# A change to a kernel

A Trainium2 kernel in raw Bass. Each change is traced through the code before it is run; then its result is given, and at the end why.

## The inputs

From the reference program:

~~~python
kernel_name = 'mk_seq_preln_d1_jaxref_r8_a8c573'
_drawn_inputs = setup_inputs
def setup_inputs(seed: int=0):
    np.random.seed(seed)
    _w = jnp.asarray
    def _L0_attn_setup():
        import jax, jax.numpy as jnp
        import numpy as np
        B, T, E, H = (2, 256, 128, 16)
        D = E // H
        key = jax.random.key(seed)
        k = jax.random.split(key, 6)
        return {'x': jax.random.normal(k[0], (B, T, E), dtype=jnp.float32), 'w_att_val': jax.random.normal(k[1], (H, D, D), dtype=jnp.float32) * (6.0 / D) ** 0.5, 'wv_w': jax.random.normal(k[2], (E, E), dtype=jnp.float32) * E ** (-0.5), 'wv_b': jnp.zeros((E,), dtype=jnp.float32), 'out_w': jax.random.normal(k[3], (E, E), dtype=jnp.float32) * E ** (-0.5), 'out_b': jnp.zeros((E,), dtype=jnp.float32)}
    _L0_attn_in = _L0_attn_setup()
    def _L0_ffn_setup():
        import jax, jax.numpy as jnp
        import numpy as np
        B, T, C, E, K, CAP, H = (8, 256, 128, 8, 2, 512, 512)
        key = jax.random.key(seed)
        ks = jax.random.split(key, 6)
        s = 0.02
        return {'x': jax.random.normal(ks[0], (B, T, C), jnp.float32), 'rw1': s * jax.random.normal(ks[1], (C, H), jnp.float32), 'rb1': jnp.zeros((H,), jnp.float32), 'rw2': s * jax.random.normal(ks[2], (H, E), jnp.float32), 'rb2': jnp.zeros((E,), jnp.float32), 'ew1': s * jax.random.normal(ks[3], (E, C, H), jnp.float32), 'eb1': jnp.zeros((E, H), jnp.float32), 'ew2': s * jax.random.normal(ks[4], (E, H, C), jnp.float32), 'eb2': jnp.zeros((E, C), jnp.float32)}
    _L0_ffn_in = _L0_ffn_setup()
    _d = {'L0_attn_x': _L0_attn_in['x'], 'L0_attn_w_att_val': _L0_attn_in['w_att_val'], 'L0_attn_wv_w': _L0_attn_in['wv_w'], 'L0_attn_wv_b': _L0_attn_in['wv_b'], 'L0_attn_out_w': _L0_attn_in['out_w'], 'L0_attn_out_b': _L0_attn_in['out_b'], 'L0_ffn_rw1': _L0_ffn_in['rw1'], 'L0_ffn_rb1': _L0_ffn_in['rb1'], 'L0_ffn_rw2': _L0_ffn_in['rw2'], 'L0_ffn_rb2': _L0_ffn_in['rb2'], 'L0_ffn_ew1': _L0_ffn_in['ew1'], 'L0_ffn_eb1': _L0_ffn_in['eb1'], 'L0_ffn_ew2': _L0_ffn_in['ew2'], 'L0_ffn_eb2': _L0_ffn_in['eb2']}
    _x0 = _d['L0_attn_x']
    _d['L0_attn_x'] = jax.random.normal(jax.random.fold_in(jax.random.key(seed), 1), (8, 512, 128), dtype=_x0.dtype)
    del _x0
    return _d
def setup_inputs(seed=0):
    import zlib
    import numpy as np
    out = dict(_drawn_inputs(seed))
    spreads = {'L0_attn_wv_b': (0.0, 0.1),
     'L0_attn_out_b': (0.0, 0.1),
     'L0_ffn_rb1': (0.0, 0.1),
     'L0_ffn_rb2': (0.0, 0.1),
     'L0_ffn_eb1': (0.0, 0.757),
     'L0_ffn_eb2': (0.0, 0.1)}
    factors = {'L0_ffn_ew1': 2.693}
    for name, (base, spread) in spreads.items():
        noise = np.random.default_rng([zlib.crc32(name.encode()), seed]).standard_normal(out[name].shape)
        drawn = base * np.exp(spread * noise) if base else spread * noise
        out[name] = jnp.asarray(drawn.astype(out[name].dtype))
    for name, factor in factors.items():
        out[name] = (out[name] * factor).astype(out[name].dtype)
    return out
~~~

## The kernel

This version passes the check below. Parts that the changes do not touch are left out, as marked.

~~~python
from contextlib import ExitStack
import concourse.bass as bass
from concourse import mybir
F32 = mybir.dt.float32
BF16 = mybir.dt.bfloat16
I32 = mybir.dt.int32
U32 = mybir.dt.uint32
ALU = mybir.AluOpType
ACT = mybir.ActivationFunctionType
AXIS = mybir.AxisListType
P = 128
NB, T, C = 8, 512, 128
NH, D = 16, 8
TT = T // P
HG = 4
GB = NH // HG
NG = NB * GB
STACK = 64
PARTS = 6
MROW = PARTS * D
NE, CAP, HID = 8, 512, 512
HC = HID // P
NTOK = NB * T
REC = C + 2
SCALE = float(D) ** -0.5
EPS = 1e-5
DROPPED = float(1 << 20)
SLOTS = 8
UNITS = HG * TT
BUSY = (0,)
BANK_PLAIN, BANK_ACC, BANK_SHARED = 3, 5, 6
SHARED = [
    (0, 0, "kT", 2, 0, 0), (0, 2, "qT", 2, 0, 0), (0, 3, "avT", -1, 0, 0), (0, 4, "oT", -1, 1, 0),
    (0, 5, "out", -1, 1, 0), (0, 6, "mT", 1, 0, 0), (0, 7, "zT", 1, 1, 0),
    (1, 0, "kT", 2, 0, 0), (1, 1, "qv", 1, 2, 0), (1, 2, "qT", 2, 0, 0), (1, 3, "avT", -1, 0, 0),
    (1, 4, "qv", 1, 2, 1), (1, 4, "yT", -1, 1, 0), (1, 5, "hid", -1, 4, 0), (1, 6, "mT", 1, 0, 0),
    (1, 7, "hid", -1, 4, 1),
    (2, 0, "kT", 2, 0, 0), (2, 0, "hid", -1, 4, 2), (2, 1, "hid", -1, 4, 3), (2, 2, "qT", 2, 0, 0),
    (2, 3, "avT", -1, 0, 0), (2, 4, "logT", -1, 1, 0), (2, 5, "logit", -1, 1, 0), (2, 6, "mT", 1, 0, 0),
    (3, 0, "kT", 2, 0, 0), (3, 2, "qT", 2, 0, 0), (3, 3, "avT", -1, 0, 0), (3, 4, "rank", -1, 1, 0),
    (3, 6, "mT", 1, 0, 0),
]
USES = ("kT", "qT", "mT", "avT", "oT", "zT", "qv", "out", "yT", "hid", "logT", "logit", "rank")
def live(i, n):
    return not isinstance(i, int) or 0 <= i < n
def need(eng, sem, count):
    if not isinstance(count, int) or count > 0:
        eng.wait_ge(sem, count)
def use_index(b, use):
    g, _, _, off, per, _ = use
    return b + off if per else GB * b + g + off
def use_exists(b, use):
    return live(use_index(b, use), NB if use[4] else NG)
def use_count(b, use):
    i = use_index(b, use)
    return i * use[4] + use[5] + 1 if use[4] else i + 1
def use_before(b, k):
    for back in range(4):
        for n in reversed(range(k if back == 0 else len(SHARED))):
            if use_exists(b - back, SHARED[n]) and use_bank(b - back, n) == use_bank(b, k):
                return SHARED[n][2], use_count(b - back, SHARED[n])
    return None
def use_bank(b, k):
    name, o = SHARED[k][2], SHARED[k][5]
    if isinstance(b, int) and (b, name) == (NB, "hid"):
        return o
    return BANK_SHARED + k % 2
def bank_named(name):
    return use_bank(0, [use[2] for use in SHARED].index(name))
def score_bank(n):
    return 1 if n == GB * UNITS - 1 else n % 3
def scores_before(b, n):
    m = n - 1
    while score_bank(m % (GB * UNITS)) != score_bank(n):
        m -= 1
    return GB * UNITS * b + m + 1
def half(i):
    return i // 2
def run_batches(eng, body):
    body(-1)
    body(0)
    body(1)
    with eng.Fori(2, NB - 2) as b:
        body(b)
    body(NB - 2)
    body(NB - 1)
    body(NB)
def build(nc, x, w_att, wv_w, wv_b, out_w, out_b, rw1, rb1, rw2, rb2, ew1, eb1, ew2, eb2, out):
    rec_d = nc.dram_tensor("dispatched_rows", (NE * CAP, REC), F32).ap()
    y_d = nc.dram_tensor("expert_rows", (2 * NTOK, C), F32).ap()
# ... lines 91 to 94 left out
    with ExitStack() as ctx:
        def sb(name, shape, dt=F32):
            return ctx.enter_context(nc.sbuf_tensor(name, shape, dt))
        def sem(name):
            return ctx.enter_context(nc.semaphore(name))
        ident = sb("ident", [P, P])
        identb = sb("identb", [P, P], BF16)
        before = sb("before", [P, P], BF16)
# ... lines 103 to 132 left out
        ks = [sb(f"ks{i}", [P, HG, T], BF16) for i in range(4)]
        qs = [sb(f"qs{i}", [P, 2, T], BF16) for i in range(2)]
        qm = [sb(f"qm{i}", [P, 2, T], BF16) for i in range(2)]
# ... lines 136 to 161 left out
        over = sb("over", [P, TT, NE])
        addr = sb("addr", [P, 1, TT, NE])
        slot_e = sb("slot_e", [P, 2, TT, NE])
        slot_f = sb("slot_f", [P, 2, TT, 1])
        slot = sb("slot", [P, 2, TT, 1], I32)
        dest = sb("dest", [P, TT, 2])
        blank = sb("blank", [P, 1, TT, REC])
        rec_l = [sb(f"rec_l{i}", [P, TT, REC]) for i in range(2)]
        w1 = [sb(f"w1_{i}", [P, HID]) for i in range(2)]
        w2 = [sb(f"w2_{i}", [P, HC, C]) for i in range(2)]
        b2 = [sb(f"b2_{i}", [P, 1, C]) for i in range(2)]
        meta = [sb(f"meta{i}", [P, TT, 2]) for i in range(2)]
        yb = sb("yb", [P, TT, C])
        xT = [sb(f"xT{i}", [P, CAP]) for i in range(2)]
        hT = [sb(f"hT{i}", [P, HC, CAP]) for i in range(2)]
        y = [sb(f"y{i}", [P, TT, C]) for i in range(2)]
        f_y = [probs[:, i, 0:2, :].rearrange("p k (t c) -> p k t c", t=TT) for i in range(2)]
        f_s = [probs[:, i, 2, :].rearrange("p (t c) -> p t c", t=TT) for i in range(2)]
        f_o = [probs[:, i, 3, :].rearrange("p (t c) -> p t c", t=TT) for i in range(2)]
        ps = ctx.enter_context(nc.psum_tensor("ps", [P, 8, 512], F32))
        plain = [ps[:, BANK_PLAIN + i, :] for i in range(2)]
        acc = ps[:, BANK_ACC, :]
        att_in, raw_in, loaded = sem("att_in"), sem("raw_in"), sem("loaded")
        xa_in, xb_in, x2_out = sem("xa_in"), sem("xb_in"), sem("x2_out")
        blank_out, rec_out = sem("blank_out"), sem("rec_out")
        pool_c, dve_c, act_c, pe_c = sem("pool_c"), sem("dve_c"), sem("act_c"), sem("pe_c")
        pool_waits, dve_waits = sem("pool_waits"), sem("dve_waits")
        kT_done_2 = sem("kT_done_2")
        full = {n: sem(f"{n}_full") for n in USES}
        done = {n: sem(f"{n}_done") for n in USES}
        score_full, exp_done = sem("score_full"), sem("exp_done")
        plain_full, max_done = sem("plain_full"), sem("max_done")
        av_part, av_out = sem("av_part"), sem("av_out")
# ... lines 195 to 203 left out
        def two(name):
            return [sem(f"{name}{r}") for r in range(2)]
        w_in, rl_in, y_out = two("w_in"), two("rl_in"), two("y_out")
        xT_full, xT_done = sem("xT_full"), sem("xT_done")
        h_full, h_act, h_dve = sem("h_full"), sem("h_act"), sem("h_dve")
        y_full, y_bias, y_done, meta_done = sem("y_full"), sem("y_bias"), sem("y_done"), sem("meta_done")
# ... lines 210 to 213 left out
        def _(sp):
# ... lines 215 to 217 left out
            sp.dma_start(w_raw[:, 1, :], out_w).then_inc(raw_in, 16)
            sp.dma_start(b_raw[0:NE * HC, :], eb1.rearrange("e (c p) -> (e c) p", p=P)).then_inc(raw_in, 16)
            sp.dma_start(b_raw[NE * HC:NE * HC + HC, :], rb1.rearrange("(c p) -> c p", p=P)).then_inc(raw_in, 16)
            sp.wait_ge(pool_c, 1)
            sp.dma_start(rw2_s[:, :, 0:NE], rw2.rearrange("(c p) e -> p c e", p=P)).then_inc(loaded, 16)
            def weights_2(e, r):
                sp.dma_start(w2[r][:, :, :], ew2[e].rearrange("(c p) n -> p c n", p=P)).then_inc(w_in[r], 16)
                sp.dma_start(b2[r][:, :, :], eb2[bass.ds(e, 1), :].rearrange("(a b) c -> a b c", a=1)
                             .broadcast_to([P, 1, C])).then_inc(w_in[r], 16)
            def prepare():
                sp.dma_start(rec_d.rearrange("(p e n) r -> p e n r", p=P, n=TT),
                             blank[:, :, :, :].broadcast_to([P, NE, TT, REC])).then_inc(blank_out, 16)
                for k in range(2):
                    for b in range(NB):
                        sp.dma_start(y_v[k, b], blank[:, 0, :, 0:C]).then_inc(blank_out, 16)
                for r in range(2):
                    sp.dma_start(w1[r][:, :], ew1[r]).then_inc(w_in[r], 16)
                    weights_2(r, r)
            def batch(b):
# ... lines 237 to 240 left out
                if live(f, NB):
                    need(sp, z_done, f)
                    sp.dma_start(x_a[:, :, :], x_in[f]).then_inc(xa_in, 16)
                if isinstance(b, int) and b == 0:
                    prepare()
                if live(k, NB):
                    sp.wait_ge(done["out"], k + 1)
                    sp.dma_start(x2_all[:, bass.ds(k, 1), :, :], x2[:, :, :]).then_inc(x2_out, 16)
            run_batches(sp, batch)
            def rows(e, r):
                need(sp, xT_full, e - 1)
                need(sp, meta_done, e - 1)
                sp.dma_start(rec_l[r][:, :, :], rec_v[e]).then_inc(rl_in[r], 16)
            def expert(e, r):
                rows(e, r)
                need(sp, h_full, HC * (e - 1))
                sp.dma_start(w1[r][:, :], ew1[e]).then_inc(w_in[r], 16)
                need(sp, y_bias, e - 1)
                weights_2(e, r)
            sp.wait_ge(rec_out, 16 * 2 * TT * NB)
            rows(0, 0)
            rows(1, 1)
            with sp.Fori(1, NE // 2) as i:
                expert(2 * i, 0)
                expert(2 * i + 1, 1)
            def finish(c, r):
                need(sp, f_sum, c - 1)
                sp.dma_start(f_y[r][:, 0, :, :], y_v[0, c]).then_inc(f_in[r], 16)
                sp.dma_start(f_y[r][:, 1, :, :], y_v[1, c]).then_inc(f_in[r], 16)
            for r in range(2):
                sp.wait_ge(y_out[r], 16 * TT * NE // 2)
            finish(0, 0)
            finish(1, 1)
            with sp.Fori(1, NB // 2) as i:
                finish(2 * i, 0)
                finish(2 * i + 1, 1)
# ... lines 277 to 279 left out
        def _(pe):
# ... lines 281 to 284 left out
            pe.transpose(ps[:, 0, 2 * P:2 * P + NE * HC + HC], b_raw[:, :],
                         ident[0:NE * HC + HC, 0:NE * HC + HC]).then_inc(pe_c, 1)
            pe.wait_ge(act_c, 1)
            pe.wait_ge(pool_c, 2)
            pe.wait_ge(loaded, 16 * 5)
            pe.wait_ge(dve_c, 2)
            def scores(b, G, g, j):
                st, pair = j // 2, j % 2
                if j == 0:
                    need(pe, done["mT"], G + 1)
                for i in range(2):
                    n = UNITS * g + 2 * j + i
                    need(pe, exp_done, scores_before(b, n))
                    pe.matmul(ps[:, score_bank(n), :], ks[g][:, 2 * pair + i, st * P:(st + 1) * P],
                              qm[g % 2][:, pair, :], start=True, stop=True).then_inc(score_full, 1)
            def values(G, g, st):
                if st == 0:
                    need(pe, av_out, G)
                    need(pe, v_done, G + 1)
                need(pe, exp_done, UNITS * G + HG * (st + 1))
                for h in range(HG):
                    mm = pe.matmul(acc[32 * h:32 * h + 32, :], va[g][:, st, h, :], probs[:, st, h, :],
                                   start=(st == 0), stop=(st == TT - 1))
                mm.then_inc(av_part, 1)
            def plain_scores(X, gx, u):
                tt, h = u // HG, u % HG
                if u == 0:
                    need(pe, done["kT"], X + 1)
                    need(pe, kT_done_2, X + 1)
                    need(pe, done["qT"], X + 1)
                need(pe, max_done, TT * HG * X + u - 1)
                pe.matmul(plain[u % 2], qs[gx % 2][:, h // 2, tt * P:(tt + 1) * P],
                          ks[gx % 4][:, h, :], start=True, stop=True).then_inc(plain_full, 1)
            def stack_transposes(shared, src):
                for pair in range(2):
                    for tt in range(TT):
                        n = pair * TT + tt
                        mm = pe.transpose(shared.bitcast(BF16)[:, n * P:(n + 1) * P],
                                          src[:, tt, 2 * pair:2 * pair + 2, :].rearrange("p h c -> p (h c)"),
                                          identb[:, :])
                return mm
            def token_transposes(shared, tile):
                for tt in range(TT):
                    mm = pe.transpose(shared[:, tt * P:(tt + 1) * P], tile(tt), ident[:, :])
                return mm
            def shared_use(b, k):
# ... lines 331 to 384 left out
                elif name == "rank":
                    need(pe, mask_done, i + 1)
                    for n, w in enumerate((before, onesb)):
                        for tt in range(TT):
                            mm = pe.matmul(shared[:, n * NE:(n + 1) * NE], w[:, :], mask[:, tt, :],
                                           start=(tt == 0), stop=(tt == TT - 1))
                mm.then_inc(full[name], 1)
            def batch(b):
                for g in range(GB):
                    G = GB * b + g
                    for j in range(SLOTS):
                        if live(G, NG):
                            scores(b, G, g, j)
                        X, gx = (G + 1, g + 1) if j < 4 else (G + 2, g + 2)
                        uses = [k for k, use in enumerate(SHARED) if use[0:2] == (g, j) and use_exists(b, use)]
                        if live(X, NG):
                            plain_scores(X, gx, (2 * j + 8) % 16)
                        if j == 1 and live(G - 1, NG):
                            values(G - 1, (g - 1) % 4, 3)
                        elif j % 2 and j > 1 and live(G, NG):
                            values(G, g, (j - 3) // 2)
                        elif j % 2 == 0:
                            for k in uses:
                                shared_use(b, k)
                        if live(X, NG):
                            plain_scores(X, gx, (2 * j + 8) % 16 + 1)
                        if j % 2:
                            for k in uses:
                                shared_use(b, k)
            run_batches(pe, batch)
            def rows_T(e, r):
                pe.wait_ge(rl_in[r], 16 * (half(e) + 1))
                need(pe, xT_done, e - 1)
                for n in range(TT):
                    mm = pe.transpose(ps[:, r, n * P:(n + 1) * P], rec_l[r][:, n, 0:C], ident[:, :])
                mm.then_inc(xT_full, 1)
            def first(e, r):
                pe.wait_ge(w_in[r], 48 * (half(e) + 1))
                pe.wait_ge(xT_done, e + 1)
                for c in range(HC):
                    need(pe, h_act if c < 2 else h_dve, 2 * (e - 1) + c % 2 + 1)
                    pe.matmul(ps[:, 2 + c, :], w1[r][:, c * P:(c + 1) * P], xT[r][:, :],
                              start=True, stop=True).then_inc(h_full, 1)
            def second(e, r):
                pe.wait_ge(h_act, 2 * (e + 1))
                pe.wait_ge(h_dve, 2 * (e + 1))
                need(pe, y_bias, e - 1)
                for n in range(TT):
                    o = ps[:, 6 + r, n * C:(n + 1) * C]
                    for c in range(HC):
                        mm = pe.matmul(o, hT[r][:, c, n * P:(n + 1) * P], w2[r][:, c, :],
                                       start=(c == 0), stop=(c == HC - 1))
                mm.then_inc(y_full, 1)
            pe.wait_ge(exp_done, UNITS * NG)
            pe.wait_ge(max_done, TT * HG * NG)
            pe.wait_ge(av_out, NG)
            pe.wait_ge(done["rank"], NB)
            rows_T(0, 0)
            first(0, 0)
            rows_T(1, 1)
            second(0, 0)
            first(1, 1)
            with pe.Fori(1, NE // 2) as i:
                for r in range(2):
                    rows_T(2 * i + r, r)
                    second(2 * i + r - 1, 1 - r)
                    first(2 * i + r, r)
            second(NE - 1, 1)
        @block.scalar
        def _(act):
            def load(dst, src):
                act.dma_start(dst, src).then_inc(loaded, 16)
            load(bv_row[:, :], wv_b.rearrange("(a c) -> a c", a=1).broadcast_to([P, C]))
            load(bo_row[:, :], out_b.rearrange("(a c) -> a c", a=1).broadcast_to([P, C]))
            load(rw1_s[:, :], rw1)
            load(rb2_row[:, :], rb2.rearrange("(a c) -> a c", a=1).broadcast_to([P, NE]))
            act.wait_ge(pool_c, 1)
            act.activation(identb[:, :], ident[:, :], ACT.Copy)
            act.wait_ge(pe_c, 1)
            act.activation(w_qv[:, 1, :], ps[:, 0, 0:P], ACT.Copy)
            act.activation(w_out[:, :], ps[:, 0, P:2 * P], ACT.Copy)
            act.activation(b_hid[:, :], ps[:, 0, 2 * P:2 * P + NE * HC + HC], ACT.Copy).then_inc(act_c, 1)
            act.wait_ge(act_c, 1)
            act.wait_ge(dve_c, 2)
            def exps(G, g, j):
                st, pair = j // 2, j % 2
                need(act, av_part, TT * (G - 1) + st + 1)
                for i in range(2):
                    act.wait_ge(score_full, UNITS * G + 2 * j + i + 1)
                    act.activation(probs[:, st, 2 * pair + i, :], ps[:, score_bank(UNITS * g + 2 * j + i), :],
                                   ACT.Exp, scale=SCALE).then_inc(exp_done, 1)
            def read_out(b, k):
                use = SHARED[k]
                g, _, name, off, _, o = use
                i = use_index(b, use)
                dst, func, bias = None, ACT.Copy, 0.0
                src = ps[:, use_bank(b, k), :]
                if name == "kT":
                    dst = ks[(g + off) % 4][0:STACK, 0:HG:2, :]
                    src = src.bitcast(BF16)[0:STACK, :].rearrange("p (a t) -> p a t", a=2)
                    need(act, score_full, UNITS * (i - 3))
                    if g in BUSY:
                        act.wait_ge(full[name], i + 1)
                        act.activation(ks[(g + off) % 4][STACK:P, 1:HG:2, :],
                                       ps[STACK:P, use_bank(b, k), :].bitcast(BF16)
                                       .rearrange("p (a t) -> p a t", a=2), ACT.Copy).then_inc(kT_done_2, 1)
                elif name == "qT":
                    dst, src = qs[(g + off) % 2][:, :, :].rearrange("p a t -> p (a t)"), src.bitcast(BF16)
                    need(act, plain_full, TT * HG * (i - 1))
                elif name == "oT":
                    dst = oT[:, :]
                    need(act, full["out"], i)
                elif name == "zT":
                    dst = zT[:, :]
                    need(act, full["qv"], 2 * i)
                elif name == "yT":
                    dst = yT[:, :]
                    need(act, full["hid"], HC * i)
                elif name == "qv":
                    dst = qv[:, 2 * o:2 * o + 2, :, :].rearrange("p t a c -> p (t a c)")
                    need(act, split_done, GB * i)
                    need(act, v_done, GB * i)
                elif name == "hid":
                    dst, func, bias = hid[:, o, :], ACT.Relu, b_hid[:, NE * HC + o:NE * HC + o + 1]
                    need(act, full["logT"], i)
                elif name == "logT":
                    dst = logT[:, :]
                    need(act, full["logit"], i)
                else:
                    return
                act.wait_ge(full[name], use_count(b, use))
                act.activation(dst, src, func, bias=bias).then_inc(done[name], 1)
            def batch(b):
                for g in range(GB):
                    G = GB * b + g
                    for j in range(SLOTS):
                        if live(G, NG):
                            exps(G, g, j)
                        if j == 1 and live(G - 1, NG):
                            act.wait_ge(av_part, TT * G)
                            need(act, full["avT"], G - 1)
                            act.activation(av[:, :], acc, ACT.Copy).then_inc(av_out, 1)
                        for k, use in enumerate(SHARED):
                            if use[0:2] == (g, j) and use_exists(b, use):
                                read_out(b, k)
                        if (g, j) == (3, 2) and live(b - 1, NB):
                            act.wait_ge(gap_done, b)
                            act.activation(e_gap[:, :], gap[:, :], ACT.Exp).then_inc(egap_done, 1)
            run_batches(act, batch)
            def expert(e, r):
                act.wait_ge(xT_full, e + 1)
                act.activation(xT[r][:, :], ps[:, r, :], ACT.Copy).then_inc(xT_done, 1)
                need(act, y_full, e - 1)
                for c in range(2):
                    act.wait_ge(h_full, HC * e + c + 1)
                    act.activation(hT[r][:, c, :], ps[:, 2 + c, :], ACT.Relu,
                                   bias=b_hid[:, bass.ds(HC * e + c, 1)]).then_inc(h_act, 1)
            expert(0, 0)
            expert(1, 1)
            with act.Fori(1, NE // 2) as i:
                expert(2 * i, 0)
                expert(2 * i + 1, 1)
            def store(c, r):
                act.wait_ge(f_done, c + 1)
                act.dma_start(out_v[c], f_o[r][:, :, :]).then_inc(done_out[r], 16)
            with act.Fori(0, NB // 2) as i:
                store(2 * i, 0)
                store(2 * i + 1, 1)
        @block.vector
        def _(v):
            v.memset(taken[:, :], 0.0)
            for i in range(4):
                v.memset(qa[i][:, :, :, MROW:STACK], 0.0)
                v.memset(ka[i][:, :, :, MROW + 2:STACK], 0.0)
                ins = v.memset(ka[i][:, :, :, MROW:MROW + 2], 1.0)
            ins.then_inc(dve_c, 1)
            def fill_keys_and_values():
                for i in range(4):
                    v.memset(ks[i][:, :, :], 0.0)
                    v.memset(va[i][:, :, :, D + 1:32], 0.0)
                    ins = v.memset(va[i][:, :, :, D:D + 1], 1.0)
                ins.then_inc(dve_c, 1)
            def statistics(part, src, stat, mv, q, i, ready):
                if part < 2:
                    for tt in (2 * part, 2 * part + 1):
                        v.bn_stats(stat[:, tt, :], src[:, tt, :]).then_inc(q, 1)
                    return
                for tt in range(TT):
                    v.wait_ge(q, TT * i + tt + 1)
                    if not isinstance(i, int):
                        v.sem_inc(dve_waits, 1)
                    a = v.bn_aggr(mv[:, tt, :], stat[:, tt, :])
                a.then_inc(ready, 1)
            def read_out(b, k):
                use = SHARED[k]
                g, _, name, off, _, _ = use
                i = use_index(b, use)
                shared = ps[:, use_bank(b, k), :]
                shared_b = shared.bitcast(BF16)
                if name == "kT" and g not in BUSY:
                    need(v, score_full, UNITS * (i - 3))
                    v.wait_ge(full["kT"], i + 1)
                    v.tensor_copy(ks[(g + off) % 4][STACK:P, 1:HG:2, :],
                                  shared_b[STACK:P, :].rearrange("p (a t) -> p a t", a=2)).then_inc(kT_done_2, 1)
                elif name == "mT":
                    need(v, score_full, UNITS * (i - 1))
                    v.wait_ge(full["mT"], i + 1)
                    v.tensor_copy(qm[(g + off) % 2][:, :, :].rearrange("p a t -> p (a t)"), shared_b)\
                     .then_inc(done["mT"], 1)
                elif name == "avT":
                    t4 = shared.rearrange("p (t h c) -> p t h c", t=TT, h=HG)
                    v.wait_ge(full["avT"], i + 1)
                    v.reciprocal(inv_sum[:, :, :, :], t4[:, :, :, D:D + 1]).then_inc(inv_q, 1)
                    v.wait_ge(inv_q, i + 1)
                    if (g + off) % GB == 0:
                        need(v, full["oT"], b + (g + off) // GB)
                    h0 = HG * ((g + off) % GB)
                    v.tensor_tensor(o_tok[:, :, h0:h0 + HG, :], t4[:, :, :, 0:D],
                                    inv_sum[:, :, :, :].broadcast_to([P, TT, HG, D]), ALU.mult)\
                     .then_inc(done["avT"], 1)
                elif name == "out":
                    v.wait_ge(xbo_done, i + 1)
                    need(v, x2_out, 16 * i)
                    need(v, y_norm, i)
                    v.wait_ge(full["out"], i + 1)
                    v.tensor_tensor(x2[:, :, :].rearrange("p t c -> p (t c)"), shared,
                                    x_bo[:, :, :].rearrange("p t c -> p (t c)"), ALU.add)\
                     .then_inc(done["out"], 1)
            CHAIN = 24
            def route(i, h):
                n = CHAIN * i + (0, 0, 0, 1, 2, 3, 4, 5, 6, 7, 8, 9, 10, 11, 11, 12, 13, 15, 17, 19, 21, 23)[h]
                def step(ins):
                    nonlocal n
                    n += 1
                    ins.then_inc(route_q, 1)
                def last():
                    v.wait_ge(route_q, n)
                def largest(k):
                    step(v.tensor_reduce(top[:, k, :, :], logits[:, :, :], AXIS.X, ALU.max))
                def at_largest(k):
                    step(v.tensor_tensor(tmp[:, :, :], logits[:, :, :], top[:, k, :, :].broadcast_to([P, TT, NE]),
                                         ALU.is_equal))
                def numbered(k):
                    step(v.tensor_tensor(tmp[:, :, :], tmp[:, :, :], falling[:, :, :].broadcast_to([P, TT, NE]),
                                         ALU.mult))
                def first_place(k):
                    step(v.tensor_reduce(pick[:, k, :, :], tmp[:, :, :], AXIS.X, ALU.max))
                def one_hot(k):
                    step(v.tensor_tensor(chosen[:, k, :, :], falling[:, :, :].broadcast_to([P, TT, NE]),
                                         pick[:, k, :, :].broadcast_to([P, TT, NE]), ALU.is_equal))
                if h == 1:
                    v.wait_ge(pool_c, 3)
                    v.wait_ge(full["logit"], i + 1)
                    need(v, egap_done, i)
                    v.tensor_tensor(logits[:, :, :],
                                    ps[:, bank_named("logit"), 0:TT * NE].rearrange("p (t e) -> p t e", t=TT),
                                    rb2_row[:, :].rearrange("p (a e) -> p a e", a=1).broadcast_to([P, TT, NE]),
                                    ALU.add).then_inc(done["logit"], 1)
                elif h == 2:
                    v.wait_ge(done["logit"], i + 1)
                    largest(0)
                elif h in (3, 9):
# ... lines 647 to 678 left out
                elif h == 16:
# ... lines 680 to 682 left out
                    step(v.tensor_tensor(rec[:, :, 1, C], e_gap[:, :], den[:, :], ALU.mult))
                    v.wait_ge(full["rank"], i + 1)
                    v.tensor_tensor(pos[:, 0, :], ps[:, bank_named("rank"), 0:NE], taken[:, :], ALU.add)
                    v.tensor_tensor(taken[:, :], ps[:, bank_named("rank"), NE:2 * NE], taken[:, :], ALU.add)\
                     .then_inc(done["rank"], 1)
                elif h == 17:
                    v.wait_ge(done["rank"], i + 1)
                    step(v.tensor_tensor(pos[:, 1, :], pos[:, 0, :], mask[:, 0, :], ALU.add))
                    last()
# ... lines 692 to 712 left out
            def maximum(X, gx, u):
                if u == 0:
                    need(v, m_done, X - 1)
                v.wait_ge(plain_full, TT * HG * X + u + 1)
                v.tensor_reduce(neg_max[gx % 2][:, u // HG, u % HG, :], plain[u % 2], AXIS.X,
                                ALU.max, negate=True).then_inc(max_done, 1)
            def side_work(b, g, h):
                if g == 1 and live(b + 2, NB) and 4 <= h < 7:
                    if h == 4:
                        v.wait_ge(xa_in, 16 * (b + 3))
                        v.wait_ge(z_done, b + 2)
                    statistics(h - 4, x_a, stat_a, mv_a, st_q, b + 2, stat_a_done)
                if g == 0 and live(b - 1, NB) and 12 <= h < 15:
                    if h == 12:
                        v.wait_ge(done["out"], b)
                    statistics(h - 12, x2, stat_b, mv_b, st2_q, b - 1, stat_b_done)
                if (g, h) >= (2, 11) and live(b - 1, NB):
                    route(b - 1, h - 10 if g == 2 else h + 6)
            def batch(b):
                for g in range(GB):
                    G = GB * b + g
                    for j in range(SLOTS):
                        X, gx = (G + 1, g + 1) if j < 4 else (G + 2, g + 2)
                        if live(X, NG):
                            maximum(X, gx, (2 * j + 8) % 16)
                        uses = [k for k, use in enumerate(SHARED) if use[0:2] == (g, j) and use_exists(b, use)]
                        if j % 2 == 0:
                            for k in uses:
# ... lines 741 to 744 left out
                        side_work(b, g, 2 * j + 1)
                        if j % 2:
                            for k in uses:
                                read_out(b, k)
            v.wait_ge(xa_in, 16)
            for part in range(3):
                statistics(part, x_a, stat_a, mv_a, st_q, 0, stat_a_done)
            fill_keys_and_values()
            v.wait_ge(dve_c, 2)
            v.wait_ge(loaded, 16 * 5)
            run_batches(v, batch)
            def expert(e, r):
                need(v, y_full, e - 1)
                for c in range(2, HC):
                    v.wait_ge(h_full, HC * e + c + 1)
                    v.tensor_scalar(hT[r][:, c, :], ps[:, 2 + c, :], b_hid[:, bass.ds(HC * e + c, 1)], 0.0,
                                    ALU.add, ALU.max).then_inc(h_dve, 1)
            def weigh(e, r):
                v.wait_ge(y_full, e + 1)
                need(v, y_done, e)
                v.tensor_tensor(yb[:, :, :], ps[:, 6 + r, :].rearrange("p (t c) -> p t c", t=TT),
                                b2[r][:, :, :].broadcast_to([P, TT, C]), ALU.add).then_inc(y_bias, 1)
                need(v, y_out[r], 16 * TT * (half(e)))
                v.wait_ge(y_bias, e + 1)
                v.wait_ge(meta_done, e + 1)
                v.tensor_tensor(y[r][:, :, :], yb[:, :, :], meta[r][:, :, 0:1].broadcast_to([P, TT, C]),
                                ALU.mult).then_inc(y_done, 1)
            expert(0, 0)
            weigh(0, 0)
            expert(1, 1)
            with v.Fori(1, NE // 2) as i:
                for r in range(2):
                    weigh(2 * i + r - 1, 1 - r)
                    expert(2 * i + r, r)
            weigh(NE - 1, 1)
            v.wait_ge(x2_out, 16 * NB)
            def finish(c, r):
                v.wait_ge(f_in[r], 32 * (half(c) + 1))
                v.tensor_tensor(f_s[r][:, :, :], f_y[r][:, 0, :, :], f_y[r][:, 1, :, :], ALU.add).then_inc(f_sum, 1)
                v.wait_ge(f_sum, c + 1)
                need(v, done_out[r], 16 * half(c))
                v.tensor_tensor(f_o[r][:, :, :], x2_all[:, bass.ds(c, 1), :, :].rearrange("p a t c -> p (a t) c"),
                                f_s[r][:, :, :], ALU.add).then_inc(f_done, 1)
            finish(0, 0)
            finish(1, 1)
            with v.Fori(1, NB // 2) as i:
                finish(2 * i, 0)
                finish(2 * i + 1, 1)
        @block.gpsimd
        def _(pool):
            q = 0
            def quiet(ins):
                nonlocal q
                q += 1
                ins.then_inc(set_q, 1)
                pool.wait_ge(set_q, q)
# ... lines 801 to 817 left out
            def router_constants():
# ... lines 819 to 829 left out
                pool.iota(dest[:, :, :], pattern=[[1, TT], [NTOK, 2]], base=0, channel_multiplier=TT,
                          allow_small_or_imprecise_dtypes=True).then_inc(pool_c, 1)
                pool.wait_ge(pool_c, 3)
            SET = q + 6
            def hold(semaphore, count):
                need(pool, semaphore, count)
                if not isinstance(count, int):
                    pool.sem_inc(pool_waits, 1)
            def split(X, gx, batches):
# ... lines 839 to 843 left out
                for n, (src, dst, first, second, ready) in enumerate((
# ... lines 845 to 855 left out
                    st = stage[:, n, :, :, :]
                    pool.tensor_scalar(st, s, 1.0, 0.0, ALU.mult, ALU.add).then_inc(split_q, 1)
                    hold(split_q, base + 3 * n + 1)
                    st3 = st.rearrange("p t h (a d) -> p (t h) a d", a=1)
# ... lines 860 to 867 left out
            def values(X, gx):
                i = gx % GB
                need(pool, dve_c, 2)
                need(pool, loaded, 16 * 5)
                hold(av_part, TT * (X - 3))
                for tt in range(TT):
                    ins = pool.tensor_tensor(
                        va[i][:, tt, :, 0:D],
                        qv[:, tt, 1, :].rearrange("p (h d) -> p h d", d=D)[:, HG * i:HG * i + HG, :],
                        bv_row[:, :].rearrange("p (h d) -> p h d", d=D)[:, HG * i:HG * i + HG, :], ALU.add)
                ins.then_inc(v_done, 1)
            def maxima(X, gx):
                i = gx % GB
                m = neg_max[gx % 2]
                hold(full["qT"], X + 1)
                hold(max_done, TT * HG * (X + 1))
                pool.tensor_scalar(qa[i][:, :, :, MROW:MROW + 1], m[:, :, :, :], 1.0, 0.0, ALU.mult, ALU.add)\
                    .then_inc(split_m, 1)
                hold(split_m, SET + X + 1)
                pool.tensor_tensor(qa[i][:, :, :, MROW + 1:MROW + 2], m[:, :, :, :],
                                   qa[i][:, :, :, MROW:MROW + 1], ALU.subtract).then_inc(m_done, 1)
            def normalise(mv, ln, sem_q, i, out_of, src, ready):
                pool.tensor_scalar(ln[:, 0, :], mv[:, :, 1], 1.0, EPS, ALU.mult, ALU.add).then_inc(sem_q, 1)
                pool.tensor_scalar(ln[:, 2, :], mv[:, :, 0], -1.0, 0.0, ALU.mult, ALU.add).then_inc(sem_q, 1)
                hold(sem_q, 3 * i + 2)
                pool.tensor_tensor(ln[:, 1, :], ln[:, 0, :], neg_half[:, :], ALU.pow).then_inc(sem_q, 1)
                hold(sem_q, 3 * i + 3)
                for tt in range(TT):
                    ins = pool.tensor_scalar(out_of(tt), src(tt), ln[:, 2, tt:tt + 1], ln[:, 1, tt:tt + 1],
                                             ALU.add, ALU.mult)
                ins.then_inc(ready, 1)
            def dispatch(k, tiles):
                hold(route_done, k + 1)
                hold(blank_out, 16 * (1 + 2 * NB))
                for tt in tiles:
                    for c in range(2):
                        pool.indirect_dma_start(
                            out=rec_d, out_offset=bass.IndirectOffsetOnAxis(
                                ap=slot[:, c, tt, :].bitcast(U32), axis=0),
                            in_=rec[:, tt, c, :], in_offset=None, bounds_check=NE * CAP - 1,
                            oob_is_err=False).then_inc(rec_out, 16)
            def batch(b):
                for g in range(GB):
                    G = GB * b + g
                    def next_split(X, gx):
                        if live(X, NG):
                            hold(z_done, b + gx // GB + 1)
                            split(X, gx, b + gx // GB + 1)
                    def next_maxima():
                        if live(G + 1, NG):
                            maxima(G + 1, g + 1)
# ... lines 919 to 935 left out
                    elif g == 1:
                        if live(b - 1, NB):
# ... lines 938 to 943 left out
                            pool.tensor_scalar(rec[:, :, :, C + 1].bitcast(I32), dest[:, :, :], 1.0, 0.0,
                                               ALU.mult, ALU.add).then_inc(dest_q, 1)
                            hold(dest_q, 2 * k + 1)
                            pool.tensor_scalar(dest[:, :, :], dest[:, :, :], 1.0, float(T), ALU.mult, ALU.add)\
                                .then_inc(dest_q, 1)
                            hold(dest_q, 2 * k + 2)
                        next_maxima()
                        next_split(G + 3, g + 3)
# ... lines 952 to 957 left out
                        next_split(G + 4, g + 4)
                    if live(G + 3, NG):
                        values(G + 3, g + 3)
                    if g == 2 and live(b, NB):
                        hold(xb_in, 16 * (b + 1))
                        hold(done["out"], b)
                        pool.tensor_tensor(x_bo[:, :, :], x_b[:, :, :],
                                           bo_row[:, :].rearrange("p (a c) -> p a c", a=1).broadcast_to([P, TT, C]),
                                           ALU.add).then_inc(xbo_done, 1)
            run_batches(pool, batch)
            dispatch(NB - 1, range(TT))
            def scatter(e, r):
                hold(y_done, e + 1)
                for n in range(TT):
                    pool.indirect_dma_start(
                        out=y_d, out_offset=bass.IndirectOffsetOnAxis(
                            ap=meta[r][:, n, 1:2].bitcast(U32), axis=0),
                        in_=y[r][:, n, :], in_offset=None, bounds_check=2 * NTOK - 1,
                        oob_is_err=False).then_inc(y_out[r], 16)
            def routing_of(e, r):
                hold(rl_in[r], 16 * (half(e) + 1))
                hold(y_out[r], 16 * TT * half(e))
                pool.tensor_copy(meta[r][:, :, :].bitcast(I32), rec_l[r][:, :, C:C + 2].bitcast(I32))\
                    .then_inc(meta_done, 1)
                hold(meta_done, e + 1)
            routing_of(0, 0)
            routing_of(1, 1)
            scatter(0, 0)
            scatter(1, 1)
            with pool.Fori(1, NE // 2) as i:
                for r in range(2):
                    routing_of(2 * i + r, r)
                    scatter(2 * i + r, r)
_INS = ['L0_attn_x', 'L0_attn_w_att_val', 'L0_attn_wv_w', 'L0_attn_wv_b', 'L0_attn_out_w', 'L0_attn_out_b',
        'L0_ffn_rw1', 'L0_ffn_rb1', 'L0_ffn_rw2', 'L0_ffn_rb2', 'L0_ffn_ew1', 'L0_ffn_eb1', 'L0_ffn_ew2',
        'L0_ffn_eb2']
_OUTS = [((NB, T, C), 'float32')]
def kernel(**inputs):
    import numpy as _np
    import concourse.bacc as _bacc
    from concourse import mybir as _mybir
# ... lines 999 to 1001 left out
    for name in _INS:
        a = _np.ascontiguousarray(inputs[name])
        arrays[f"in_{name}_dram"] = a
        args.append(nc.dram_tensor(f"in_{name}_dram", a.shape, _mybir.dt.from_np(a.dtype), kind="ExternalInput").ap())
    for i, (shape, dtype) in enumerate(_OUTS):
        dt = _mybir.dt.from_np(_np.dtype(dtype))
        args.append(nc.dram_tensor(f"out_{i}_dram", shape, dt, kind="ExternalOutput").ap())
# ... lines 1009 to 1013 left out
~~~

## The check

Each version is built for the chip and then run in the instruction-level simulator with its race detector on. The run must end, and the outputs must be finite and agree with the reference within bounds. A version can fail by a data race, a semaphore race, a deadlock, NaN or inf, wrong values, a read of memory that it has not written, or a refusal by the build. The simulator fills memory that was never written with NaN and refuses most reads of bytes that still belong to an earlier tile.

## Change 1, to the kernel above

~~~diff
--- before.py
+++ after.py
@@ -27,7 +27,6 @@
 DROPPED = float(1 << 20)
 SLOTS = 8
 UNITS = HG * TT
-BUSY = (0,)
 BANK_PLAIN, BANK_ACC, BANK_SHARED = 3, 5, 6
 SHARED = [
     (0, 0, "kT", 2, 0, 0), (0, 2, "qT", 2, 0, 0), (0, 3, "avT", -1, 0, 0), (0, 4, "oT", -1, 1, 0),
@@ -171,7 +170,7 @@
         w2 = [sb(f"w2_{i}", [P, HC, C]) for i in range(2)]
         b2 = [sb(f"b2_{i}", [P, 1, C]) for i in range(2)]
         meta = [sb(f"meta{i}", [P, TT, 2]) for i in range(2)]
-        yb = sb("yb", [P, TT, C])
+        yb = [sb(f"yb{i}", [P, TT, C]) for i in range(2)]
         xT = [sb(f"xT{i}", [P, CAP]) for i in range(2)]
         hT = [sb(f"hT{i}", [P, HC, CAP]) for i in range(2)]
         y = [sb(f"y{i}", [P, TT, C]) for i in range(2)]
@@ -255,7 +254,7 @@
                 rows(e, r)
                 need(sp, h_full, HC * (e - 1))
                 sp.dma_start(w1[r][:, :], ew1[e]).then_inc(w_in[r], 16)
-                need(sp, y_bias, e - 1)
+                need(sp, y_bias, TT * (e - 1))
                 weights_2(e, r)
             sp.wait_ge(rec_out, 16 * 2 * TT * NB)
             rows(0, 0)
@@ -418,37 +417,41 @@
                 for n in range(TT):
                     mm = pe.transpose(ps[:, r, n * P:(n + 1) * P], rec_l[r][:, n, 0:C], ident[:, :])
                 mm.then_inc(xT_full, 1)
-            def first(e, r):
+            def first(e, r, chunks):
                 pe.wait_ge(w_in[r], 48 * (half(e) + 1))
                 pe.wait_ge(xT_done, e + 1)
-                for c in range(HC):
+                for c in chunks:
                     need(pe, h_act if c < 2 else h_dve, 2 * (e - 1) + c % 2 + 1)
                     pe.matmul(ps[:, 2 + c, :], w1[r][:, c * P:(c + 1) * P], xT[r][:, :],
                               start=True, stop=True).then_inc(h_full, 1)
             def second(e, r):
                 pe.wait_ge(h_act, 2 * (e + 1))
                 pe.wait_ge(h_dve, 2 * (e + 1))
-                need(pe, y_bias, e - 1)
+                need(pe, y_bias, TT * (e - 1))
                 for n in range(TT):
-                    o = ps[:, 6 + r, n * C:(n + 1) * C]
                     for c in range(HC):
-                        mm = pe.matmul(o, hT[r][:, c, n * P:(n + 1) * P], w2[r][:, c, :],
-                                       start=(c == 0), stop=(c == HC - 1))
-                mm.then_inc(y_full, 1)
+                        mm = pe.matmul(ps[:, 6 + r, n * C:(n + 1) * C], hT[r][:, c, n * P:(n + 1) * P],
+                                       w2[r][:, c, :], start=(c == 0), stop=(c == HC - 1))
+                    mm.then_inc(y_full, 1)
+            def expert(e, r, last=False):
+                first(e, r, (0, 1))
+                second(e - 1, 1 - r)
+                first(e, r, (2, 3))
+                if not last:
+                    rows_T(e + 1, 1 - r)
             pe.wait_ge(exp_done, UNITS * NG)
             pe.wait_ge(max_done, TT * HG * NG)
             pe.wait_ge(av_out, NG)
             pe.wait_ge(done["rank"], NB)
             rows_T(0, 0)
-            first(0, 0)
+            first(0, 0, range(HC))
             rows_T(1, 1)
-            second(0, 0)
-            first(1, 1)
-            with pe.Fori(1, NE // 2) as i:
-                for r in range(2):
-                    rows_T(2 * i + r, r)
-                    second(2 * i + r - 1, 1 - r)
-                    first(2 * i + r, r)
+            expert(1, 1)
+            with pe.Fori(1, NE // 2 - 1) as i:
+                expert(2 * i, 0)
+                expert(2 * i + 1, 1)
+            expert(NE - 2, 0)
+            expert(NE - 1, 1, last=True)
             second(NE - 1, 1)
         @block.scalar
         def _(act):
@@ -483,14 +486,12 @@
                     dst = ks[(g + off) % 4][0:STACK, 0:HG:2, :]
                     src = src.bitcast(BF16)[0:STACK, :].rearrange("p (a t) -> p a t", a=2)
                     need(act, score_full, UNITS * (i - 3))
-                    if g in BUSY:
-                        act.wait_ge(full[name], i + 1)
-                        act.activation(ks[(g + off) % 4][STACK:P, 1:HG:2, :],
-                                       ps[STACK:P, use_bank(b, k), :].bitcast(BF16)
-                                       .rearrange("p (a t) -> p a t", a=2), ACT.Copy).then_inc(kT_done_2, 1)
                 elif name == "qT":
                     dst, src = qs[(g + off) % 2][:, :, :].rearrange("p a t -> p (a t)"), src.bitcast(BF16)
                     need(act, plain_full, TT * HG * (i - 1))
+                elif name == "mT":
+                    dst, src = qm[(g + off) % 2][:, :, :].rearrange("p a t -> p (a t)"), src.bitcast(BF16)
+                    need(act, score_full, UNITS * (i - 1))
                 elif name == "oT":
                     dst = oT[:, :]
                     need(act, full["out"], i)
@@ -534,7 +535,7 @@
             def expert(e, r):
                 act.wait_ge(xT_full, e + 1)
                 act.activation(xT[r][:, :], ps[:, r, :], ACT.Copy).then_inc(xT_done, 1)
-                need(act, y_full, e - 1)
+                need(act, y_full, TT * (e - 1))
                 for c in range(2):
                     act.wait_ge(h_full, HC * e + c + 1)
                     act.activation(hT[r][:, c, :], ps[:, 2 + c, :], ACT.Relu,
@@ -581,16 +582,11 @@
                 i = use_index(b, use)
                 shared = ps[:, use_bank(b, k), :]
                 shared_b = shared.bitcast(BF16)
-                if name == "kT" and g not in BUSY:
+                if name == "kT":
                     need(v, score_full, UNITS * (i - 3))
                     v.wait_ge(full["kT"], i + 1)
                     v.tensor_copy(ks[(g + off) % 4][STACK:P, 1:HG:2, :],
                                   shared_b[STACK:P, :].rearrange("p (a t) -> p a t", a=2)).then_inc(kT_done_2, 1)
-                elif name == "mT":
-                    need(v, score_full, UNITS * (i - 1))
-                    v.wait_ge(full["mT"], i + 1)
-                    v.tensor_copy(qm[(g + off) % 2][:, :, :].rearrange("p a t -> p (a t)"), shared_b)\
-                     .then_inc(done["mT"], 1)
                 elif name == "avT":
                     t4 = shared.rearrange("p (t h c) -> p t h c", t=TT, h=HG)
                     v.wait_ge(full["avT"], i + 1)
@@ -754,21 +750,22 @@
             v.wait_ge(loaded, 16 * 5)
             run_batches(v, batch)
             def expert(e, r):
-                need(v, y_full, e - 1)
+                need(v, y_full, TT * (e - 1))
                 for c in range(2, HC):
                     v.wait_ge(h_full, HC * e + c + 1)
                     v.tensor_scalar(hT[r][:, c, :], ps[:, 2 + c, :], b_hid[:, bass.ds(HC * e + c, 1)], 0.0,
                                     ALU.add, ALU.max).then_inc(h_dve, 1)
             def weigh(e, r):
-                v.wait_ge(y_full, e + 1)
-                need(v, y_done, e)
-                v.tensor_tensor(yb[:, :, :], ps[:, 6 + r, :].rearrange("p (t c) -> p t c", t=TT),
-                                b2[r][:, :, :].broadcast_to([P, TT, C]), ALU.add).then_inc(y_bias, 1)
                 need(v, y_out[r], 16 * TT * (half(e)))
-                v.wait_ge(y_bias, e + 1)
                 v.wait_ge(meta_done, e + 1)
-                v.tensor_tensor(y[r][:, :, :], yb[:, :, :], meta[r][:, :, 0:1].broadcast_to([P, TT, C]),
-                                ALU.mult).then_inc(y_done, 1)
+                for n in range(TT):
+                    v.wait_ge(y_full, TT * e + n + 1)
+                    v.tensor_tensor(yb[r][:, n, :], ps[:, 6 + r, n * C:(n + 1) * C], b2[r][:, 0, :], ALU.add)\
+                     .then_inc(y_bias, 1)
+                for n in range(TT):
+                    v.wait_ge(y_bias, TT * e + n + 1)
+                    v.tensor_tensor(y[r][:, n, :], yb[r][:, n, :],
+                                    meta[r][:, n, 0:1].broadcast_to([P, C]), ALU.mult).then_inc(y_done, 1)
             expert(0, 0)
             weigh(0, 0)
             expert(1, 1)
@@ -967,8 +964,8 @@
             run_batches(pool, batch)
             dispatch(NB - 1, range(TT))
             def scatter(e, r):
-                hold(y_done, e + 1)
                 for n in range(TT):
+                    hold(y_done, TT * e + n + 1)
                     pool.indirect_dma_start(
                         out=y_d, out_offset=bass.IndirectOffsetOnAxis(
                             ap=meta[r][:, n, 1:2].bitcast(U32), axis=0),
~~~

### Trace

1. Hunks in order.
- `BUSY` is removed.
- `yb` becomes two tiles [P, TT, C], adding 2 KiB per partition.
- SP `expert`: the `y_bias` wait is scaled by TT.
- PE: `first` takes `chunks`; `second` increments `y_full` once per n, four times per expert, into bank `6 + r`; a new `expert` orders first(0,1), second(e-1), first(2,3), rows_T(e+1); the loop bounds change.
- ACT `read_out`: the upper kT copy leaves; the mT copy into `qm` arrives, with `done["mT"]`.
- ACT `expert`: the `y_full` wait is scaled.
- DVE `read_out`: the upper kT copy runs for every g; the mT copy leaves.
- DVE `expert`: the `y_full` wait is scaled. `weigh` works per n; `need(v, y_done, e)` is removed; `y_bias` and `y_done` count four per expert.
- Pool `scatter`: holds `y_done` per n.

2. kT on two engines. After `full["kT"]`, ACT reads partitions `0:STACK` (0 to 63) and DVE reads `STACK:P` (64 to 127) of one bank. The Trainium skill, page "PSUM — Partial Sum Buffer", states that two engines collide only within one bank and one 32-partition quadrant. Quadrants 0,1 and 2,3 are disjoint. The SBUF writes are `ks[..][0:STACK, 0:HG:2]` and `ks[..][STACK:P, 1:HG:2]`, also disjoint. `kT_done_2` now has one incrementer, DVE, once per group, after `need(v, score_full, UNITS * (i - 3))` and `wait_ge(full["kT"], i + 1)`; these are the same two waits the removed ACT block relied on. PE's `need(pe, kT_done_2, X + 1)` counts correctly. The wait for reuse of the bank sits in `shared_use`, whose lines are left out; no verdict rests on it.

3. mT on ACT. The entry (g, 6, "mT", off 1) gives i = G + 1. ACT waits `score_full >= 16 * G` before overwriting `qm[(g+1) % 2]`, last read by the scores of group G - 1, which end at count 16·G. It then waits `full["mT"] >= i + 1` through `use_count`, and increments `done["mT"]`. At slot (g, 6) ACT has already run `exps(G, g, 6)`, needing `score_full >= 16G + 14`, and PE issues those scores before its slot-6 shared use. PE needs `done["mT"] >= G + 2` only at j = 0 of the next group. A bf16 PSUM read by ACT is legal. No cycle appears here.

4. PE order in the expert phase. Written out: rows_T(0), first(0, all), rows_T(1), then expert(1): first(1,(0,1)), second(0), first(1,(2,3)), rows_T(2). `Fori(1, 3)` gives i = 1, 2: experts 2 to 5. Then expert(6), expert(7, last), second(7). Every expert gets four `h_full` increments in order c = 0..3, so `HC * e + c + 1` still names chunk c.

5. Can the new order deadlock? first(1,(0,1)) needs `xT_done >= 2`, and `h_act >= 1, 2`. ACT expert(0) gives `h_act` 2 after `h_full` 2; ACT expert(1) copies xT after `xT_full >= 2`. second(0) needs `h_act >= 2`, `h_dve >= 2`: DVE expert(0) supplies them. first(1,(2,3)) needs `h_dve >= 1, 2`, met. rows_T(2) needs `rl_in[0] >= 32`; SP rows(2,0) needs `xT_full >= 1` and `meta_done >= 1`, met early. first(2,(0,1)) needs `w_in[0] >= 96`: SP needs `h_full >= 4` and `y_bias >= 4`; weigh(0) gives that after `y_full` 4 from second(0), already issued. ACT expert(2) needs `y_full >= 4`, met. Middle trip, e = 4: first(4) needs `w_in[0] >= 144`, SP needs `h_full >= 12`, `y_bias >= 12` from weigh(2), which needs second(2) (issued in expert(3)), `y_out[0] >= 64` and `meta_done >= 3`. Pool gives `meta_done` 3 after scatter(1), which needs weigh(1), which needs second(1) in expert(2). SP rows(4) needs `meta_done >= 3` likewise. rows_T(e+1) needs `meta_done >= e`, hence scatter(e-2), weigh(e-2), second(e-2), issued one expert earlier. Last: second(7) needs `h_dve >= 16`; DVE runs expert(7) after weigh(6), with second(6) issued before first(7,(2,3)). The chain is acyclic.

6. xT overwrite. ACT writes `xT[r]` for e after `xT_full >= e + 1`; the last readers are first(e-2,(2,3)), issued before rows_T(e-1) and rows_T(e). The Trainium skill, page "TensorE: Matmul & The Clock Gate", states that matmuls start and end in program order, so the increment on rows_T(e) follows them. Bank r reuse is held by `need(pe, xT_done, e - 1)`.

7. Scaled waits. `hT[r]` for e is overwritten after `y_full >= 4(e-1)`, the end of second(e-2), its reader. second(e) rewrites bank `6 + r` after `y_bias >= 4(e-1)`, all four bias adds of weigh(e-2). `w2[r]` and `b2[r]` reload after the same count. `y[r]` is rewritten after `y_out[r] >= 64 * half(e)`. These counts agree with the new increments.

8. Bank 6 + r inside one expert: does DVE read while PE still writes? For e = 0, second(0,0) writes `ps[:, 6, n*128:(n+1)*128]` for n = 0..3. Each slice is 128 fp32 = 512 bytes, so all four lie in the one 2 KiB bank 6, on all 128 partitions. After the four matmuls of n = 0, `y_full` becomes 1. weigh(0,0) does `v.wait_ge(y_full, TT * e + n + 1)` = 1 and reads `ps[:, 6, 0:128]`. Is DVE free at that moment? It has finished expert(0), which second(0) itself required; `need(v, y_out[0], 0)` emits nothing; `meta_done >= 1` follows `rl_in[0] >= 16`, which rows_T(0) already needed. So DVE is waiting at that line. PE goes straight on to n = 1, 2, 3 with no wait between them, writing columns 128 to 511 of bank 6. No semaphore orders the DVE read of n = 0 against those twelve matmuls. The page on PSUM cited in step 2 states that a different address in the same bank and quadrant still collides, and that guarding goes by bank and quadrant, not by address. The old code read the bank only after the single increment on the last matmul. The new read is an unordered TensorE-write against VectorE-read pair in one bank, on all four quadrants, and it recurs for every expert.

9. The removed `need(v, y_done, e)`. `yb[r]` is read by the multiplies of weigh(e-2) and rewritten in weigh(e). `need(v, y_out[r], 64 * half(e))` now comes first; those scatters were issued after `hold(y_done, ...)` for each n of e-2, so the reads are complete. Each multiply waits `y_bias >= 4e + n + 1` for the add that wrote its slice of `yb[r]`. That closes it.

10. Scatter per n: `hold(y_done, TT * e + n + 1)` precedes the DMA that reads `y[r][:, n, :]`; DVE meanwhile writes other slices of SBUF only. Operands `b2[r][:, 0, :]` and the broadcast of `meta` are SBUF with one PSUM input at most. The 2 KiB growth is small, and the total cannot be formed from the printed lines.

11. Weighing. The counts, the PE reordering and the mT and kT moves close on printed lines, apart from the unseen waits in `shared_use`. The fault in step 8 is unordered on every schedule and is met at expert 0. The data values of slice n are complete when read, so only the bank conflict would flag it. The forecast is a failure by a PSUM bank conflict on bank 6, reported as a data race.

Verdict before the run: it fails with a data race (chance of passing: 10 in 100).

### Result

The version failed with a data race.

~~~text
PsumBankConflict: PSUM bank conflict (core 0): DVE READ(ps) and the earlier PE WRITE(ps) both use PSUM bank 6, partitions 0-31, and nothing orders them: the earlier instruction is PE instruction #2783 and engine DVE is only synchronized with PE instructions through #2773.
Prior Instruction I-3478 :  PE Matmult out=[dt.float32@ps_set+3456:[[4096, 128], [1, 128]]] in=[dt.float32@w2_0_set+128:[[512, 128], [1, 128]], dt.float32@hT0_set+896:[[2048, 128], [1, 128]]] start_tensor_calc=False stop_tensor_calc=False tile_size=(128, 128) tile_position=(0, 0) 
Current Instruction I-6765 : DVE TensorTensor wait:S[y_full]>=1 out=[dt.float32@yb0_set:[[512, 128], [1, 128]]] in=[dt.float32@ps_set+3072:[[4096, 128], [1, 128]], dt.float32@b2_0_set:[[128, 128], [1, 128]]] op=AluOpType.add  update:S[y_bias]++1
~~~

## Trying a fix

Step 8 found this. DVE's `y_full` count 1 covers PE #2773; the conflicting #2783 writes slice n = 3 (`ps` offset 3456), while the add reads slice 0 at 3072, both bank 6. The adds can wait for all four increments; eight occupied banks leave slices no separate ones.

~~~diff
--- before.py
+++ after.py
@@ -759,6 +759,6 @@
                 need(v, y_out[r], 16 * TT * (half(e)))
                 v.wait_ge(meta_done, e + 1)
+                v.wait_ge(y_full, TT * (e + 1))
                 for n in range(TT):
-                    v.wait_ge(y_full, TT * e + n + 1)
                     v.tensor_tensor(yb[r][:, n, :], ps[:, 6 + r, n * C:(n + 1) * C], b2[r][:, 0, :], ALU.add)\
                      .then_inc(y_bias, 1)
~~~

`y_full >= TT * (e + 1)` covers the last matmul of second(e), so no write to bank 6 + r remains when the adds begin; second(e + 2) already waits for all four adds. second(e) needs nothing from weigh(e), so no cycle arises. Slice-wise adds, multiplies and scatters stay. The remaining risk is a fault later in the expert phase that the early stop hid, such as in `yb` or scatter ordering; the printed counts close there. Chance of passing: 88 in 100.

The patched version passed the check.

The run confirms that holding the adds until `y_full >= TT * (e + 1)` removes the conflict; the patched version was not run on a chip. It is a cure: no matmul of `second(e)` can still write the bank. It gives up the overlap of early adds with later matmuls, while the per-slice scatters stay. A single increment in `second`, with the counts rescaled, would also do. The other hunks were not tested alone.

## Why change 1 failed

The deciding rule comes from the Trainium skill, page "PSUM — Partial Sum Buffer": two engines must be ordered by bank and quadrant, not by address. Before the change the single increment on the last matmul of `second` protected the read. A chip would be exposed too (not run): that page reports a collision error and wrong read data even at disjoint columns.

The trace in hindsight. Step 8 decided it, with the right bank and expert. Steps 2 and 11 left the bank-reuse wait in the left-out `shared_use` open. The patched version keeps the kT and mT moves, the reordered PE expert loop, the two `yb` tiles without `need(v, y_done, e)`, the scaled counts and the per-n scatter holds. Those parts passed the check in the simulator together and not hunk by hunk; that says nothing about the chip. Step 5 is too general where it draws `scatter(e-2)` from `meta_done >= e` for every `rows_T(e+1)`: for e = 1 and e = 2 the counts come from `routing_of(0, 0)` and `routing_of(1, 1)`, which Pool issues before the first scatter. The real need there is smaller than the one traced, so it adds no cycle.

To carry over. When a matmul group's completion increment is split into finer pieces so that a reader can start early, compute the PSUM bank and partitions of every piece. If the pieces share a bank and quadrant, a semaphore must order each read against the matmuls of every other piece there: either the read waits for the last of them, as in this patch, or the later matmuls wait for the read.
